# Layer 0 adjacency mask moved from a PE matmul into a Pool add on the relu term, with the mask re-encoded and the Pool loop regrouped

A Trainium2 kernel in raw Bass, reviewed for correctness before it was run.

## The reference

~~~python
import numpy as np
import jax
import jax.numpy as jnp
def _softmax(x, axis=-1):
    return jax.nn.softmax(x, axis=axis)
def _gelu(x):
    return jax.nn.gelu(x, approximate=True)
def _silu(x):
    return jax.nn.silu(x)
def _sigmoid(x):
    return jax.nn.sigmoid(x)
def _layernorm(x, axis=-1, eps=1e-05):
    m = jnp.mean(x, axis=axis, keepdims=True)
    v = jnp.var(x, axis=axis, keepdims=True)
    return (x - m) / jnp.sqrt(v + eps)
def _scatter_add(tgt, idx, src, axis=0):
    return tgt.at[idx].add(src)
def _segment_sum(src, seg, n):
    return jax.ops.segment_sum(src, seg, n)
kernel_name = 'mk_adj_preln_d4_adj_r2_65c21f'
def setup_inputs(seed: int=0):
    np.random.seed(seed)
    _w = jnp.asarray
    def _rec_inputs():
        import jax
        import jax.numpy as jnp
        _gk = jax.random.key(seed)
        x = -0.000929 + 1 * jax.random.normal(jax.random.fold_in(_gk, 1), (4096, 128), jnp.float32)
        _a = jax.random.bernoulli(jax.random.fold_in(_gk, 2), 0.00195312, (4096, 4096))
        _a = jnp.logical_or(_a, jnp.swapaxes(_a, -1, -2))
        _a = jnp.logical_or(_a, jnp.eye(4096, dtype=bool))
        adj = _a.astype(jnp.int32)
        return (x, adj)
    x, adj = _rec_inputs()
    def _L0_gnn_setup():
        import jax, jax.numpy as jnp
        import numpy as np
        NEG_BIG = -9000000000000000.0
        LEAKY_SLOPE = 0.2
        key = jax.random.key(seed)
        k1, k2, k3 = jax.random.split(key, 3)
        N, M, D = (4096, 4096, 128)
        qs = jax.random.normal(k1, (N, D), dtype=jnp.float32)
        ks = jax.random.normal(k2, (M, D), dtype=jnp.float32)
        HpGraph_e_k = jax.random.randint(k3, (N, M), 0, 2, dtype=jnp.int32)
        return {'qs': qs, 'ks': ks, 'HpGraph_e_k': HpGraph_e_k}
    _L0_gnn_all = _L0_gnn_setup()
    _L0_gnn_in = {k: v for k, v in _L0_gnn_all.items() if k in ('ks',)}
    del _L0_gnn_all
    def _L1_gnn_setup():
        import jax, jax.numpy as jnp
        import numpy as np
        N, IN_DIM, OUT_DIM, H = (2048, 128, 128, 4)
        HEAD_DIM = OUT_DIM // H
        NEG_SLOPE = 0.2
        key = jax.random.key(seed)
        k1, k2, k3, k4, k5 = jax.random.split(key, 5)
        x = jax.random.normal(k1, (N, IN_DIM), dtype=jnp.float32)
        adj = jax.random.randint(k2, (N, N), 0, 2, dtype=jnp.int32)
        W = jax.random.normal(k3, (OUT_DIM, IN_DIM), dtype=jnp.float32) * (1.0 / np.sqrt(IN_DIM))
        attn_src = jax.random.normal(k4, (1, H, HEAD_DIM), dtype=jnp.float32) * 0.1
        attn_dst = jax.random.normal(k5, (1, H, HEAD_DIM), dtype=jnp.float32) * 0.1
        return {'x': x, 'adj': adj, 'W': W, 'attn_src': attn_src, 'attn_dst': attn_dst}
    _L1_gnn_all = _L1_gnn_setup()
    _L1_gnn_in = {k: v for k, v in _L1_gnn_all.items() if k in ('W', 'attn_src', 'attn_dst')}
    del _L1_gnn_all
    def _L2_gnn_setup():
        import jax, jax.numpy as jnp
        import numpy as np
        ALPHA = 0.2
        NEG_INF = -9000000000000000.0
        key = jax.random.key(seed)
        k1, k2, k3, k4 = jax.random.split(key, 4)
        N, F_IN, F_OUT = (4096, 128, 128)
        h = jax.random.normal(k1, (N, F_IN), dtype=jnp.float32)
        adj = jax.random.randint(k2, (N, N), 0, 2, dtype=jnp.int32)
        W = jax.random.normal(k3, (F_IN, F_OUT), dtype=jnp.float32) * (1.414 / np.sqrt(F_IN))
        a = jax.random.normal(k4, (2 * F_OUT, 1), dtype=jnp.float32) * (1.414 / np.sqrt(2 * F_OUT))
        return {'h': h, 'adj': adj, 'W': W, 'a': a}
    _L2_gnn_all = _L2_gnn_setup()
    _L2_gnn_in = {k: v for k, v in _L2_gnn_all.items() if k in ('W', 'a')}
    del _L2_gnn_all
    def _L3_gnn_setup():
        import jax, jax.numpy as jnp
        import numpy as np
        NEG_INF = -9000000000000000.0
        ALPHA = 0.2
        key = jax.random.key(seed)
        k1, k2, k3, k4 = jax.random.split(key, 4)
        N, F_IN, H, D = (4096, 128, 4, 32)
        h = jax.random.normal(k1, (N, F_IN), dtype=jnp.float32)
        adj = jax.random.randint(k2, (N, N), 0, 2, dtype=jnp.int32)
        W = jax.random.normal(k3, (F_IN, H * D), dtype=jnp.float32) * (1.0 / np.sqrt(F_IN))
        a = jax.random.normal(k4, (1, H, 2 * D), dtype=jnp.float32)
        return {'h': h, 'adj': adj, 'W': W, 'a': a}
    _L3_gnn_all = _L3_gnn_setup()
    _L3_gnn_in = {k: v for k, v in _L3_gnn_all.items() if k in ('W', 'a')}
    del _L3_gnn_all
    return {'x': x, 'adj': adj, 'L0_gnn_ks': _L0_gnn_in['ks'], 'L1_gnn_W': _L1_gnn_in['W'], 'L1_gnn_attn_src': _L1_gnn_in['attn_src'], 'L1_gnn_attn_dst': _L1_gnn_in['attn_dst'], 'L2_gnn_W': _L2_gnn_in['W'], 'L2_gnn_a': _L2_gnn_in['a'], 'L3_gnn_W': _L3_gnn_in['W'], 'L3_gnn_a': _L3_gnn_in['a']}
def reference(x, adj, L0_gnn_ks, L1_gnn_W, L1_gnn_attn_src, L1_gnn_attn_dst, L2_gnn_W, L2_gnn_a, L3_gnn_W, L3_gnn_a):
    import jax
    import jax.numpy as jnp
    def _L0_gnn_ref(qs, ks, HpGraph_e_k):
        import jax, jax.numpy as jnp
        import numpy as np
        NEG_BIG = -9000000000000000.0
        LEAKY_SLOPE = 0.2
        scores = jnp.einsum('nd,md->nm', qs, ks)
        scores = jax.nn.leaky_relu(scores, negative_slope=LEAKY_SLOPE)
        scores = jnp.where(HpGraph_e_k > 0, scores, NEG_BIG)
        attn = jax.nn.softmax(scores, axis=1)
        return jnp.einsum('nm,md->nd', attn, ks)
    def _L1_gnn_ref(x, adj, W, attn_src, attn_dst):
        import jax, jax.numpy as jnp
        import numpy as np
        N, IN_DIM, OUT_DIM, H = (2048, 128, 128, 4)
        HEAD_DIM = OUT_DIM // H
        NEG_SLOPE = 0.2
        n = x.shape[0]
        h = (x @ W.T).reshape(n, H, HEAD_DIM)
        e_src = jnp.sum(h * attn_src, axis=-1)
        e_dst = jnp.sum(h * attn_dst, axis=-1)
        e = e_src[:, None, :] + e_dst[None, :, :]
        e = jax.nn.leaky_relu(e, negative_slope=NEG_SLOPE)
        e = jnp.where((adj == 0)[:, :, None], -jnp.inf, e)
        alpha = jax.nn.softmax(e, axis=1)
        out = jnp.einsum('ijh,jhd->ihd', alpha, h)
        return out.reshape(n, -1)
    def _L2_gnn_ref(h, adj, W, a):
        import jax, jax.numpy as jnp
        import numpy as np
        ALPHA = 0.2
        NEG_INF = -9000000000000000.0
        Wh = h @ W
        F_out = W.shape[1]
        e_src = Wh @ a[:F_out, 0]
        e_dst = Wh @ a[F_out:, 0]
        e = jax.nn.leaky_relu(e_src[:, None] + e_dst[None, :], negative_slope=ALPHA)
        attention = jax.nn.softmax(jnp.where(adj > 0, e, NEG_INF), axis=1)
        h_prime = attention @ Wh
        return h_prime
    def _L3_gnn_ref(h, adj, W, a):
        import jax, jax.numpy as jnp
        import numpy as np
        NEG_INF = -9000000000000000.0
        ALPHA = 0.2
        N = h.shape[0]
        H = a.shape[1]
        D = a.shape[2] // 2
        Wh = (h @ W).reshape(N, H, D)
        a_src = a[0, :, :D]
        a_dst = a[0, :, D:]
        s_src = jnp.einsum('nhd,hd->nh', Wh, a_src)
        s_dst = jnp.einsum('nhd,hd->nh', Wh, a_dst)
        e = s_src[:, None, :] + s_dst[None, :, :]
        e = jnp.where(e >= 0, e, ALPHA * e)
        e = jnp.where(adj[:, :, None] > 0, e, NEG_INF)
        attention = jax.nn.softmax(e, axis=1)
        h_prime = jnp.einsum('ijh,jhd->ihd', attention, Wh)
        return jax.nn.elu(h_prime.reshape(N, H * D))
    h = jnp.maximum(_layernorm(x, axis=-1), 0.0)
    x = x + _L0_gnn_ref(h, L0_gnn_ks, adj)
    h = jnp.maximum(_layernorm(x, axis=-1), 0.0)
    x = x + _L1_gnn_ref(h, adj, L1_gnn_W, L1_gnn_attn_src, L1_gnn_attn_dst)
    h = jnp.maximum(_layernorm(x, axis=-1), 0.0)
    x = x + _L2_gnn_ref(h, adj, L2_gnn_W, L2_gnn_a)
    h = jnp.maximum(_layernorm(x, axis=-1), 0.0)
    x = x + _L3_gnn_ref(h, adj, L3_gnn_W, L3_gnn_a)
    return x
_drawn_inputs = setup_inputs
def setup_inputs(seed=0):
    import zlib
    import numpy as np
    out = dict(_drawn_inputs(seed))
    spreads = {}
    factors = {'L1_gnn_attn_src': 6.687, 'L1_gnn_attn_dst': 2.682}
    for name, (base, spread) in spreads.items():
        noise = np.random.default_rng([zlib.crc32(name.encode()), seed]).standard_normal(out[name].shape)
        drawn = base * np.exp(spread * noise) if base else spread * noise
        out[name] = jnp.asarray(drawn.astype(out[name].dtype))
    for name, factor in factors.items():
        out[name] = (out[name] * factor).astype(out[name].dtype)
    return out
~~~

## The kernel before

This version passed the check below.

Parts that the change does not touch are left out, as marked.

~~~python
from contextlib import ExitStack
import concourse.bass as bass
from concourse import mybir
F32 = mybir.dt.float32
BF16 = mybir.dt.bfloat16
I32 = mybir.dt.int32
U8 = mybir.dt.uint8
BYTES = {F32: 4, I32: 4, BF16: 2, U8: 1}
ALU = mybir.AluOpType
ACT = mybir.ActivationFunctionType
AX_X = mybir.AxisListType.X
RMAX = bass.bass_isa.ReduceOp.max
N, D, P = 4096, 128, 128
NT = N // P
CH = 512
NC = N // CH
Q = CH // P
EPS = 1e-5
SLOPE = 0.2
BIG = 2.0 ** 100
STEEP = 1e30
RING = 8
ON_ACT = [k for k in range(NT) if k % 16 not in (2, 5, 8, 11, 14)]
ALONE = [k for k in range(NT) if k not in ON_ACT]
GATES = len(ON_ACT) // 2
REDUCE_AT = 10
STATS_AT = 26
STAT_TILES = 8
RESTS = 3
PIECES = 4
LAG = 2
HEADS = {1: 4, 2: 1, 3: 4}
def per(a, b):
    return a // b
def live(t):
    return not isinstance(t, int) or 0 <= t < NT
def lagging(t, ch, lag):
    return (t - 1, ch - lag) if ch >= lag else (t - 2, ch - lag + NC)
def v_after(a, least):
    return not isinstance(a, int) or a >= least
def held(eng, a):
# ... lines 42 to 52 left out
def kernel_body(nc, x, adj, ks, w1, a1_src, a1_dst, w2, a2, w3, a3, out, layers=4):
    ctx = ExitStack()
    with ctx:
# ... lines 56 to 60 left out
            size *= BYTES[dtype]
            if at is None:
                at = top[0]
                top[0] = (at + size + 31) // 32 * 32
            return nc.alloc_sbuf_tensor_at(name, shape, dtype, offset=at)
        def place_bytes(name, shape, dtype):
            b = place(name, shape[:-1] + [shape[-1] * BYTES[dtype]], U8)
            return b, b[(slice(None),) * len(shape)].bitcast(dtype)
        def run(view, at, n, dtype):
            return view[(slice(None),) * (len(view.shape) - 1) + (bass.ds(at, n * BYTES[dtype]),)].bitcast(dtype)
        def sem(name):
            return ctx.enter_context(nc.semaphore(name))
        x_sb = place("x_sb", [P, NT, D], F32)
        ident = place("ident", [P, P], F32)
        identb = place("identb", [P, P], BF16)
        big_ident = place("big_ident", [P, P], BF16)
        ones_col = place("ones_col", [P, 1], F32)
        minus_half = place("minus_half", [P, STAT_TILES], F32)
        minus_one = place("minus_one", [P, 2 * Q], F32)
        w_ext = {L: place(f"w_ext{L}", [P, D + 2 * HEADS[L]], F32) for L in HEADS}
        warm = place("warm", [P, 2 * len(HEADS)], F32)
        stats = place("stats", [P, NT, 6], F32)
        mean = place("mean", [P, NT], F32)
        rstd = place("rstd", [P, NT], F32)
        st_tmp = place("st_tmp", [P, 7, STAT_TILES], F32)
        stat_const = place("stat_const", [P, 3, STAT_TILES], F32)
        phase = top[0]
        ks_T = place("ks_T", [P, N], F32)
        ks_nat = place("ks_nat", [P, NT, D], F32)
        adj_in = place("adj_in", [P, 2, N], I32)
        mask = place("mask", [P, 2, N], BF16)
        relu4 = place("relu4", [P, 4, CH], F32)
        score = place("score", [P, 2, N], F32)
        prob_T = place("prob_T", [P, 4, CH], F32)
        adjT_out = place("adjT_out", [P, 2, NT, P], BF16)
        h_T = place("h_T", [P, N], F32)
        h_tile = place("h_tile", [P, 2, P], F32)
        norm0 = place("norm0", [P, 2, Q, D], F32)
# ... lines 99 to 108 left out
        TROW = max(Shape(h).row for h in HEADS.values())
        WMAX = max(Shape(h).w for h in HEADS.values())
# ... lines 111 to 148 left out
        ps = ctx.enter_context(nc.psum_tensor("ps", [P, 8 * CH], F32))
        ps_b = ps[:, :].bitcast(BF16)
        adjT_d = nc.dram_tensor("adjT_d", [NT, P, NT * P], BF16).ap()
        s_d = {L: nc.dram_tensor(f"s_d{L}", [HEADS[L], N], F32).ap() for L in HEADS}
        loaded = {n: sem(f"loaded_{n}") for n in ("w", "a")}
        x_loaded = [sem(f"x_loaded{i}") for i in range(PIECES)]
        ks_loaded = [sem(f"ks_loaded{i}") for i in range(PIECES)]
        set_up = sem("set_up")
        w_turned = sem("w_turned")
        w_copied = sem("w_copied")
        wa_ready = sem("wa_ready")
        w_done = sem("w_done")
        ks_turned = sem("ks_turned")
        ks_copied = sem("ks_copied")
        adj_loaded = [sem("adj_loaded0"), sem("adj_loaded1")]
        mask_ready = sem("mask_ready")
        h_tile_ready = sem("h_tile_ready")
        s_ready = sem("s_ready")
        relu_ready = sem("relu_ready")
        score_ready = sem("score_ready")
        neg_ready = sem("neg_ready")
        p_ready = sem("p_ready")
        turned = sem("turned")
        prob_ready = sem("prob_ready")
        prob_used = sem("prob_used")
        mt_turned = sem("mt_turned")
        mt_copied = sem("mt_copied")
        adjT_stored = [sem("adjT_stored0"), sem("adjT_stored1")]
        x_ready = {L: sem(f"x_ready{L}") for L in range(4)}
        row_step = sem("row_step")
        stored = sem("stored")
        block = ctx.enter_context(nc.Block())
        ig_of = lambda L, m: per(m, Shape(HEADS[L]).pairs)
        S = {}
        for L in [0] + list(HEADS):
# ... lines 184 to 190 left out
        X_DONE = {0: NT, **{L: NC * Shape(h).pairs for L, h in HEADS.items()}}
# ... lines 192 to 219 left out
        def layer_dma(sp, L):
            s, c = S[L], Shape(HEADS[L])
            def load_adjT(ig, parity):
                sp.dma_start(adjT[:, :, parity * NT * P:(parity + 1) * NT * P],
                             adjT_d[bass.ds(ig * Q, Q)].rearrange("q p c -> p q c")).then_inc(s["adjT_in"], 16)
            def load_s(m):
                ig = ig_of(L, m)
# ... lines 227 to 230 left out
                src = s_d[L][bass.ds(rows, n), bass.ds(ig * CH, CH)]
                sp.dma_start(s_bc[:, bass.ds(slot * CH, n * CH)].rearrange("p (h c) -> p h c", h=n), src.partition_broadcast(P)).then_inc(s["s_bc_in"], 16)
            sp.wait_ge(x_ready[L - 1], X_DONE[L - 1])
            sp.wait_ge(s["s_row_copied"], 1)
# ... lines 235 to 258 left out
        def _(sp):
# ... lines 260 to 268 left out
            for i, w in enumerate((w1, w2, w3)):
                sp.dma_start(w_in[:, i, :], w).then_inc(loaded["w"], 16)
            sp.wait_ge(set_up, 5)
            n = 0
            for h in range(4):
# ... lines 274 to 282 left out
            load_adj(1, 1)
            def step(t, parity, more=True):
                if more:
                    sp.wait_ge(mask_ready, (t + 1) * NC)
                    load_adj(t + 2, parity)
                sp.wait_ge(mt_copied, (t + 1) * NC)
                sp.dma_start(adjT_d[bass.ds(t, 1)].rearrange("a p c -> (a p) c"),
                             adjT_out[:, parity].rearrange("p t c -> p (t c)")).then_inc(adjT_stored[parity], 16)
# ... lines 291 to 305 left out
            else:
                with sp.Fori(0, NC, 1) as g:
                    sp.wait_ge(tail["y"], g + 1)
                    sp.dma_start(out[bass.ds(g * CH, CH), :].rearrange("(t p) d -> p t d", p=P),
                                 x_sb[:, bass.ds(g * Q, Q), :]).then_inc(stored, 16)
                sp.wait_ge(stored, 16 * NC)
        STATS = 10
        def row_stats(pool, L, i, t, n):
            s = S[L]
            k = [0]
# ... lines 316 to 318 left out
            def wait():
                pool.wait_ge(s["stat_step"], i * STATS + k[0])
            at = bass.ds(t, n)
            pool.wait_ge(s["stat"], t + n)
            me, mo, ve, vo = (stats[:, at, j] for j in (1, 4, 2, 5))
            t0, t1, t2, t3, t4, t5, veps = (st_tmp[:, j, 0:n] for j in range(7))
# ... lines 325 to 340 left out
        def layer_pool(pool, L):
            s, c = S[L], Shape(HEADS[L])
            H, dh, w = c.H, c.dh, c.w
            if L == 1:
                layer0_stored(pool)
            nc.gpsimd.memset(wh_view(0, NT, c)[:, :, :, dh], 1.0).then_inc(s["ones"], 1)
            pool.wait_ge(s["d_max"], 1)
            nc.gpsimd.partition_all_reduce(d_top[:, 0:H], d_max[:, 0:H], P, RMAX).then_inc(s["d_top"], 1)
            def last_part(g, slot):
                pool.wait_ge(s["mid"], g + 1)
                nc.gpsimd.tensor_tensor(table_view(g, 2, c), prod_view(rest, slot, c), table_view(g, 1, c),
                                        ALU.subtract).then_inc(s["table"], 1)
# ... lines 353 to 364 left out
            STEPS = (4 if c.split else 5) + (L != 3)
            def combine(m, ig, h):
                k = [0]
                def wait():
                    pool.wait_ge(s["pool_step"], m * STEPS + k[0])
                def step(ins):
                    k[0] += 1
# ... lines 372 to 374 left out
                tt = nc.gpsimd.tensor_tensor
                pool.wait_ge(s["reduced"], 2 * (m + 1))
                fs = f_sum
                if not c.split:
# ... lines 379 to 390 left out
                if L == 3:
                    dst = o_all[:, bass.ds(ig * Q, Q), cols].rearrange("p q (h d) -> p q h d", h=nh)
                    tt(dst, tb[:, :, :, 0:dh], rb, ALU.mult).then_inc(x_ready[L], 1)
                else:
                    step(tt(ta[:, :, :, 0:dh], tb[:, :, :, 0:dh], rb, ALU.mult))
                    wait()
                    xv = x_sb[:, bass.ds(ig * Q, Q), cols].rearrange("p q (h d) -> p q h d", h=nh)
                    tt(xv, xv, ta[:, :, :, 0:dh], ALU.add).then_inc(x_ready[L], 1)
                pool.wait_ge(x_ready[L], m + 1)
                assert k[0] == STEPS
            with pool.Fori(0, NC, 1) as ig:
                for p in range(c.pairs):
                    combine(ig * c.pairs + p, ig, p * 2)
                if L < 3:
                    row_stats(pool, L + 1, ig, ig * Q, Q)
        @block.gpsimd
        def _(pool):
            nc.gpsimd.memset(ident[:, :], 0.0).then_inc(set_up, 1)
            nc.gpsimd.memset(ones_col[:, :], 1.0).then_inc(set_up, 1)
            nc.gpsimd.memset(minus_half[:, :], -0.5).then_inc(set_up, 1)
            nc.gpsimd.memset(a_blk[:, :, :], 0.0).then_inc(set_up, 1)
            nc.gpsimd.memset(minus_one[:, :], -1.0).then_inc(set_up, 1)
            for j, value in enumerate((0.5, 1.0 / D, EPS)):
                nc.gpsimd.memset(stat_const[:, j, :], value).then_inc(set_up, 1)
            pool.wait_ge(set_up, 8)
            nc.gpsimd.affine_select(out=ident[:, :], in_=ident[:, :], compare_op=ALU.not_equal, fill=1.0,
                                    base=0, pattern=[[-1, P]], channel_multiplier=1).then_inc(set_up, 1)
            pool.wait_ge(set_up, 9)
            nc.gpsimd.tensor_copy(identb[:, :], ident[:, :]).then_inc(set_up, 1)
            nc.gpsimd.tensor_scalar(big_ident[:, :], ident[:, :], BIG, 0.0, ALU.mult, ALU.add).then_inc(set_up, 1)
            for i in range(NT // STAT_TILES):
                row_stats(pool, 0, i, i * STAT_TILES, STAT_TILES)
            def step(t, parity):
                pool.wait_ge(s_ready, t * NC)
                nc.gpsimd.tensor_copy(h_tile[:, 1 - parity, :], h_T[:, bass.ds((t + 1) * P, P)]
                                      ).then_inc(h_tile_ready, 1)
                if v_after(t, 2):
                    row_stats(pool, 1, t - 2, t - 2, 1)
            pool.wait_ge(S[0]["h_done"], NC)
            nc.gpsimd.tensor_copy(h_tile[:, 0, :], h_T[:, 0:P]).then_inc(h_tile_ready, 1)
            for t in range(3):
                step(t, t % 2)
            with pool.Fori(1, NT // 2 - 1, 1) as t_at:
                t = t_at * 2 + 1
                step(t, 1)
                step(t + 1, 0)
            for t in range(NT - 3, NT):
                row_stats(pool, 1, t, t, 1)
            for L in HEADS:
                if L >= layers:
                    break
                layer_pool(pool, L)
        def h_relu(act, L):
            s = S[L]
            if L == 1:
                layer0_stored(act)
            def group(g, parity):
                act.wait_ge(s["h_turned"], g + 1)
                if L == 0:
                    dst = h_T[:, bass.ds(g * CH, CH)]
                else:
                    dst = h_grp[:, parity, :]
                    if v_after(g, 2):
                        act.wait_ge(s["proj"], g - 1)
                nc.scalar.activation(dst, ps[:, parity * CH:(parity + 1) * CH], ACT.Relu).then_inc(s["h_done"], 1)
                if L and v_after(g, 1):
                    copy_wh(g - 1, 1 - parity)
            def copy_wh(g, parity):
                c = Shape(HEADS[L])
                act.wait_ge(s["proj"], g + 1)
                src = ps[:, (2 + 2 * parity) * CH:(4 + 2 * parity) * CH].rearrange("p (q c) -> p q c", q=Q)
                nc.scalar.copy(wh_view(g * Q, Q, c)[:, :, :, 0:c.dh],
# ... lines 463 to 467 left out
        def load_function(L, i, function):
            at = 2 * (L - 1) + i
            nc.scalar.activation(warm[:, at:at + 1], ones_col[:, :], function)
        def layer_act(act, L):
            s, c = S[L], Shape(HEADS[L])
            H, w = c.H, c.w
            n = NT * H
            load_function(L, 0, ACT.Exp)
            h_relu(act, L)
            act.wait_ge(s["s_row_turned"], 1)
            nc.scalar.copy(s_row[0:n, :], ps[0:n, 6 * CH:6 * CH + P]).then_inc(s["s_row_copied"], 1)
            act.wait_ge(s["rel"], 1)
            nc.scalar.activation(ef[:, 0, 0:n], d_rel[:, 0:n], ACT.Exp).then_inc(s["ef"], 1)
            nc.scalar.activation(ef[:, 1, 0:n], d_rel[:, 0:n], ACT.Exp, scale=SLOPE).then_inc(s["ef"], 1)
            act.wait_ge(s["rel"], 3)
            nc.scalar.activation(ab[:, :, 0:n], s_lim[:, :, 0:n], ACT.Exp).then_inc(s["ef"], 1)
            load_function(L, 1, ACT.Sigmoid)
            def high(g, parity):
                act.wait_ge(s["prod"], 2 * (g + 1))
                nc.scalar.copy(table_view(g, 0, c), prod_view(prod, parity, c)).then_inc(s["hi"], 1)
            def middle(g, slot):
                act.wait_ge(s["r1"], g + 1)
                nc.scalar.copy(table_view(g, 1, c), prod_view(rest, slot, c)).then_inc(s["mid"], 1)
            for g in range(NC + 1):
                if g < NC:
                    high(g, g % 2)
                if g > 0:
                    middle(g - 1, (g - 1) % RESTS)
            act.wait_ge(s["neg"], 3 if c.split else 2)
            def sweep(row, h, gi, sw, flip):
                for i, k in enumerate(ON_ACT):
                    if v_after(sw, 1) or i >= GATES:
                        act.wait_ge(s["gate_used"], gi + i + 1 - GATES)
                    at = h + k * H
                    nc.scalar.activation(gates[:, i % GATES, :], row, ACT.Sigmoid,
                                         bias=steep_d[:, 1 if flip else 0, at:at + 1],
                                         scale=-STEEP if flip else STEEP).then_inc(s["gate"], 1)
            def pair(m, parity):
                act.wait_ge(s["s_bc_in"], 16 * (m + 1))
                for hf in range(2):
                    sw = m * 2 + hf
                    sweep(s_row_of(c, parity, hf), head_of(c, parity, hf), held(act, sw * len(ON_ACT)), sw, c.split and hf)
            each_pair(act, c, pair)
        @block.scalar
        def _(act):
            for g in range(NC):
                act.wait_ge(ks_turned, g + 1)
                nc.scalar.copy(ks_T[:, g * CH:(g + 1) * CH], ps[:, (g % 2) * CH:(g % 2 + 1) * CH]).then_inc(ks_copied, 1)
            h_relu(act, 0)
            act.wait_ge(set_up, 11)
            def step(t, parity, scores=True, probs=True):
                v, vp = t - 1, 1 - parity
                first = isinstance(t, int)
                for ch in range(NC):
                    if probs:
                        nv = v * NC + ch
                        if ch == 0:
                            act.wait_ge(neg_ready, v + 1)
                            if v_after(v, 1):
                                act.wait_ge(row_step, 3 * v - 2)
                        sl = score[:, vp, ch * CH:(ch + 1) * CH]
                        nc.scalar.activation(sl, sl, ACT.Exp, bias=neg_max[:, vp:vp + 1],
                                             accum_out=row_sum[:, vp, ch:ch + 1]).then_inc(p_ready, 1)
                    if scores:
                        n = t * NC + ch
                        act.wait_ge(s_ready, n + 1)
                        if not first or n >= 4:
                            act.wait_ge(score_ready, n - 3)
                        nc.scalar.activation(relu4[:, ch % 4, :], ps[:, (ch % 4) * CH:(ch % 4 + 1) * CH], ACT.Relu,
                                             scale=1.0 / SLOPE - 1.0).then_inc(relu_ready, 1)
                        act.wait_ge(mt_turned, n + 1)
                        if ch == 0 and (not first or t >= 2):
                            act.wait_ge(adjT_stored[parity], 16 * per(t, 2))
                        mt = ps_b[:, 4 * 2 * CH:4 * 2 * CH + CH]
                        nc.scalar.activation(adjT_out[:, parity, ch * Q:(ch + 1) * Q, :].rearrange("p t c -> p (t c)"),
                                             mt, ACT.Identity, bias=ones_col[:, 0:1]).then_inc(mt_copied, 1)
            step(0, 0, probs=False)
            step(1, 1)
            with act.Fori(1, NT // 2, 1) as t_at:
                t = t_at * 2
                step(t, 0)
                step(t + 1, 1)
            step(NT, 0, scores=False)
            for L in HEADS:
                if L >= layers:
                    break
                layer_act(act, L)
            if layers == 4:
                for g in range(NC):
                    act.wait_ge(tail["neg"], g + 1)
                    o = group_rows(o_all, g)
                    nc.scalar.activation(o, o, ACT.Exp).then_inc(tail["exp"], 1)
        def tile_stats(dve, L, t, n):
            for k in range(n):
                nc.vector.bn_stats(stats[:, bass.ds(t + k, 1), :].rearrange("p a b -> p (a b)"),
                                   x_sb[:, bass.ds(t + k, 1), :].rearrange("p a b -> p (a b)")).then_inc(S[L]["stat"], 1)
        def layer_norm(dve, L):
            s = S[L]
# ... lines 566 to 568 left out
            def group(g, parity):
# ... lines 570 to 573 left out
                for q in range(Q):
                    t = g * Q + q
                    nc.vector.tensor_scalar(buf[:, parity, q, :], x_sb[:, bass.ds(t, 1), :].rearrange("p a b -> p (a b)"),
                                            mean[:, bass.ds(t, 1)], rstd[:, bass.ds(t, 1)],
                                            ALU.subtract, ALU.mult).then_inc(s["normed"], 1)
                if L and v_after(g, 2):
                    after_projection(g - 2, parity)
# ... lines 581 to 600 left out
        def elu_sum(dve, g):
# ... lines 602 to 604 left out
            nc.vector.scalar_tensor_tensor(out=xv, in0=group_rows(o_all, g), scalar=-1.0, in1=xv,
                                           op0=ALU.add, op1=ALU.add).then_inc(tail["y"], 1)
        def layer_dve(dve, L):
            s, c = S[L], Shape(HEADS[L])
# ... lines 609 to 614 left out
            sv, dv = (sd[:, e, 0:n].rearrange("p (h t) -> p t h", h=H) for e in range(2))
            nc.vector.tensor_scalar(flat(neg_d[:, 0:n]), dv, -1.0, None, ALU.mult).then_inc(s["neg"], 1)
            nc.vector.tensor_scalar(flat(steep_d[:, 0, 0:n]), dv, STEEP, None, ALU.mult).then_inc(s["neg"], 1)
            if c.split:
                nc.vector.tensor_scalar(flat(steep_d[:, 1, 0:n]), dv, -STEEP, None, ALU.mult).then_inc(s["neg"], 1)
            dve.wait_ge(s["d_top"], 1)
            tb = d_top[:, 0:H].unsqueeze(1).to_broadcast([P, NT, H])
            nc.vector.tensor_tensor(flat(d_rel[:, 0:n]), dv, tb, ALU.subtract).then_inc(s["rel"], 1)
            nc.vector.tensor_tensor(flat(s_top[:, 0:n]), sv, tb, ALU.add).then_inc(s["s_top"], 1)
            dve.wait_ge(s["s_top"], 1)
            nc.vector.tensor_scalar(s_lim[:, 0, 0:n], s_top[:, 0:n], 1.0 - SLOPE, 0.0, ALU.mult, ALU.min).then_inc(s["rel"], 1)
            nc.vector.tensor_scalar(s_lim[:, 1, 0:n], s_top[:, 0:n], SLOPE - 1.0, 0.0, ALU.mult, ALU.min).then_inc(s["rel"], 1)
            def product(g, parity):
                pv = prod[:, parity, 0:Q * H * 2 * w].rearrange("p (t h e w) -> p t h e w", t=Q, h=H, e=2)
# ... lines 629 to 632 left out
                for e in range(2):
                    nc.vector.tensor_tensor(
                        pv[:, :, :, e, :], wh_view(g * Q, Q, c),
                        efv[:, e, bass.ds(g * Q, Q), :].unsqueeze(3).to_broadcast([P, Q, H, w]), ALU.mult).then_inc(s["prod"], 1)
            def first_rest(g, parity, slot):
                dve.wait_ge(s["hi"], g + 1)
                if g >= RESTS:
# ... lines 640 to 672 left out
            def reduce(m, parity, hf):
# ... lines 674 to 677 left out
                if c.split:
                    src = ps[:, hf * 4 * CH:(hf + 1) * 4 * CH].rearrange("p (q c) -> p q c", q=Q)[:, :, 0:3 * w]
                    nc.vector.tensor_reduce(red[:, hf, 0:Q * w].rearrange("p (q w) -> p q w", q=Q),
                                            src.rearrange("p q (s w) -> p q w s", s=3), AX_X, ALU.add).then_inc(s["reduced"], 1)
                    return
                if hf:
# ... lines 684 to 688 left out
                nc.vector.tensor_reduce(red[:, hf, 0:Q * 2 * w].rearrange("p (q e w) -> p q e w", q=Q, e=2),
                                        src.rearrange("p q (e s w) -> p q e w s", e=2, s=3), AX_X, ALU.add).then_inc(s["reduced"], 1)
            def pair(m, parity):
                dve.wait_ge(s["s_bc_in"], 16 * (m + 1))
# ... lines 693 to 716 left out
        def _(dve):
            for i in range(PIECES):
                dve.wait_ge(x_loaded[i], 16)
                tile_stats(dve, 0, i * NT // PIECES, NT // PIECES)
            layer_norm(dve, 0)
            dve.wait_ge(w_turned, 1)
            nc.vector.tensor_copy(w_turn[:, :, :].rearrange("p a b -> p (a b)"), ps[:, 6 * CH:6 * CH + 3 * P]).then_inc(w_copied, 1)
            dve.wait_ge(wa_ready, 1)
            for i, L in enumerate(HEADS):
                w = w_turn[:, 0, :] if i == 0 else w_in[:, i, :]
                nc.vector.tensor_copy(w_ext[L][:, 0:D], w).then_inc(w_done, 1)
                nc.vector.tensor_copy(w_ext[L][:, D:D + 2 * HEADS[L]],
                                      ps[:, 7 * CH + 8 * i:7 * CH + 8 * i + 2 * HEADS[L]]).then_inc(w_done, 1)
            def cast(t, parity, ch):
                nc.vector.tensor_scalar(mask[:, parity, ch * CH:(ch + 1) * CH], adj_in[:, parity, ch * CH:(ch + 1) * CH],
                                        0.0, -1.0, ALU.is_gt, ALU.add).then_inc(mask_ready, 1)
            def update(v, parity, last=False):
                dve.wait_ge(p_ready, (v + 1) * NC)
                nc.vector.tensor_reduce(den0[:, parity:parity + 1], row_sum[:, parity, :], AX_X, ALU.add).then_inc(row_step, 1)
                done = 3 * v + 2 - last
                dve.wait_ge(row_step, done + 1)
                nc.vector.reciprocal(rden0[:, parity:parity + 1], den0[:, parity:parity + 1]).then_inc(row_step, 1)
                dve.wait_ge(row_step, done + 2)
                dve.wait_ge(prob_used, (v + 1) * NC)
                xv = x_sb[:, bass.ds(v, 1), :].rearrange("p a d -> p (a d)")
                nc.vector.scalar_tensor_tensor(out=xv, in0=ps[:, 7 * CH:7 * CH + D],
                                               scalar=rden0[:, parity:parity + 1], in1=xv,
                                               op0=ALU.mult, op1=ALU.add).then_inc(x_ready[0], 1)
            def step(t, parity):
                scores, nxt = live(t), live(t + 1)
                for ch in range(NC if live(t - 1) or scores else LAG):
                    if ch == LAG + 1 and live(t - 2):
                        update(t - 2, parity)
                    if nxt and ch == 0:
                        dve.wait_ge(adj_loaded[1 - parity], 16 * (per(t + 1, 2) + 1))
                    if nxt and v_after(t, 1):
                        dve.wait_ge(mt_turned, (t - 1) * NC + ch + 1)
                    if scores:
                        if v_after(t, 2) and ch == 0:
                            dve.wait_ge(turned, (t - 1) * NC - LAG)
                        if v_after(t, 2) and ch == NC - LAG:
                            dve.wait_ge(turned, (t - 1) * NC)
                        dve.wait_ge(relu_ready, t * NC + ch + 1)
                    if nxt:
                        cast(t + 1, 1 - parity, ch)
                    if scores:
                        nc.vector.tensor_tensor_reduce(
                            out=score[:, parity, ch * CH:(ch + 1) * CH], in0=ps[:, (ch % 4) * CH:(ch % 4 + 1) * CH],
                            in1=relu4[:, ch % 4, :], scale=SLOPE, scalar=-3e38, op0=ALU.add, op1=ALU.max,
                            accum_out=row_max[:, parity, ch:ch + 1]).then_inc(score_ready, 1)
                    v, cc = lagging(t, ch, LAG)
                    if live(v):
                        nv = v * NC + cc
                        dve.wait_ge(turned, nv + 1)
                        if v_after(nv, 4):
                            dve.wait_ge(prob_used, nv - 3)
                        nc.vector.tensor_copy(prob_T[:, cc % 4, :], ps[:, (5 + cc % 2) * CH:(6 + cc % 2) * CH]).then_inc(prob_ready, 1)
                    if ch == LAG + 3 and live(t - 2):
                        dve.wait_ge(x_ready[0], t - 1)
                        tile_stats(dve, 1, t - 2, 1)
                if scores:
# ... lines 778 to 782 left out
                    nc.vector.tensor_scalar(neg_max[:, parity:parity + 1], row_top[:, parity:parity + 1], -1.0, None,
                                            ALU.mult).then_inc(neg_ready, 1)
            def top_count(t):
                return t + 1 if isinstance(t, int) and t < 2 else 3 * t - 1
# ... lines 787 to 811 left out
        def h_turn(pe, L):
# ... lines 813 to 837 left out
            if L:
# ... lines 839 to 841 left out
                nc.tensor.transpose(ps[0:n, 6 * CH:6 * CH + P], sd[:, 0, 0:n],
                                    ident[:, :]).then_inc(s["s_row_turned"], 1)
        def layer_pe(pe, L):
            s, c = S[L], Shape(HEADS[L])
            w = c.w
            pe.wait_ge(s["proj_sd"], NC)
            def sweep(head, gi, ni, mask_at, parity, hf, start_up):
                for k in range(NT):
# ... lines 850 to 864 left out
                    else:
# ... lines 866 to 868 left out
                        for q in range(Q):
                            at = 2 * hf * CH + q * 2 * P
                            last = nc.tensor.matmul(ps[:, at:at + 6 * w], steps[:, slot, q * P:(q + 1) * P], rows,
                                                    start=start and q % 2 == 0, stop=False, skip_group_check=True)
                            if by_mask:
                                at = (4 + 2 * parity) * CH + q * 2 * P
                                mk = run(adjT_b[:, q], mask_at + k * P * 2, P, BF16)
                                last = nc.tensor.matmul(ps[:, at:at + 6 * w], mk, both[:, :, 1, :],
                                                        start=start and q % 2 == 0, stop=False, skip_group_check=True)
                    last.then_inc(s["step_used"], 1)
            def pair(m, parity):
                pe.wait_ge(s["adjT_in"], 16 * (ig_of(L, m) + 1))
                for hf in range(2):
                    sw = m * 2 + hf
                    if v_after(sw, 2):
                        pe.wait_ge(s["reduced"], sw - 1)
                    sweep(head_of(c, parity, hf), held(pe, sw * len(ON_ACT)), held(pe, sw * len(ALONE)),
                          held(pe, adjT_half(c, m, parity, hf)), parity, hf, isinstance(m, int) and m * 2 + hf < (2 if c.split else 1))
            each_pair(pe, c, pair)
        @block.tensor
        def _(pe):
            pe.wait_ge(set_up, 11)
            for g in range(NC):
                if g % (NC // PIECES) == 0:
                    pe.wait_ge(ks_loaded[g // (NC // PIECES)], 16)
                if g >= 2:
                    pe.wait_ge(ks_copied, g - 1)
                for q in range(Q):
                    last = nc.tensor.transpose(ps[:, (g % 2) * CH + q * P:(g % 2) * CH + (q + 1) * P],
                                               ks_nat[:, g * Q + q, :], ident[:, :])
                last.then_inc(ks_turned, 1)
            pe.wait_ge(ks_copied, NC)
            h_turn(pe, 0)
            pe.wait_ge(loaded["w"], 48)
            for i in range(3):
                last = nc.tensor.transpose(ps[:, 6 * CH + i * P:6 * CH + (i + 1) * P], w_in[:, i, :], ident[:, :])
            last.then_inc(w_turned, 1)
            pe.wait_ge(w_copied, 1)
            pe.wait_ge(loaded["a"], 16 * 18)
            for i in range(3):
                w = w_in[:, 0, :] if i == 0 else w_turn[:, i, :]
                last = nc.tensor.matmul(ps[:, 7 * CH + 8 * i:7 * CH + 8 * i + 8], w, a_blk[:, i, :], start=True, stop=True,
                                        skip_group_check=True)
            last.then_inc(wa_ready, 1)
            pe.wait_ge(S[0]["h_done"], NC)
            pe.wait_ge(w_done, 6)
            def step(t, parity):
                for ch in range(NC if live(t - 1) or live(t) else LAG + 1):
                    if live(t):
                        n = t * NC + ch
                        if ch == 0:
                            pe.wait_ge(h_tile_ready, t + 1)
                        if v_after(n, 4):
                            pe.wait_ge(score_ready, n - 3)
                        pe.wait_ge(mask_ready, n + 1)
                        bank = ps[:, (ch % 4) * CH:(ch % 4 + 1) * CH]
                        nc.tensor.matmul(bank, h_tile[:, parity, :], ks_T[:, ch * CH:(ch + 1) * CH], start=True, stop=False)
                        nc.tensor.matmul(bank, big_ident[:, :], mask[:, parity, ch * CH:(ch + 1) * CH],
                                         start=False, stop=True).then_inc(s_ready, 1)
                        if v_after(n, 1):
                            pe.wait_ge(mt_copied, n)
                        for q in range(Q):
                            at = 4 * 2 * CH + q * P
                            last = nc.tensor.transpose(ps_b[:, at:at + P],
                                                       mask[:, parity, ch * CH + q * P:ch * CH + (q + 1) * P], identb[:, :])
                        last.then_inc(mt_turned, 1)
                    v, cc = lagging(t, ch, LAG)
                    if live(v):
                        nv, vp = v * NC + cc, (parity + (ch >= LAG)) % 2
                        pe.wait_ge(p_ready, nv + 1)
                        if v_after(nv, 2):
                            pe.wait_ge(prob_ready, nv - 1)
                        for q in range(Q):
                            at = (5 + cc % 2) * CH + q * P
                            last = nc.tensor.transpose(ps[:, at:at + P],
                                                       score[:, vp, cc * CH + q * P:cc * CH + (q + 1) * P], ident[:, :])
                        last.then_inc(turned, 1)
                    v, cc = lagging(t, ch, LAG + 1)
# ... lines 947 to 970 left out
_INS = ["x", "adj", "L0_gnn_ks", "L1_gnn_W", "L1_gnn_attn_src", "L1_gnn_attn_dst", "L2_gnn_W", "L2_gnn_a",
        "L3_gnn_W", "L3_gnn_a"]
LAYERS = 4
def kernel(**inputs):
# ... lines 975 to 980 left out
    for name in _INS:
        a = _np.ascontiguousarray(inputs[name])
        arrays[f"in_{name}_dram"] = a
        args.append(nc.dram_tensor(f"in_{name}_dram", a.shape, _mybir.dt.from_np(a.dtype), kind="ExternalInput").ap())
    args.append(nc.dram_tensor("out_0_dram", (N, D), F32, kind="ExternalOutput").ap())
# ... lines 986 to 989 left out
~~~

## The change

Layer 0 used to apply the mask with a second matmul, `big_ident` times a -1/0 mask, accumulated onto each score bank. The mask is now stored directly as -2^100 or zero, and Pool adds it in place to the `relu4` slot that the DVE later adds to the raw score. This takes one 512-column matmul per chunk off the PE and lets the score matmul start before the mask is cast. A new semaphore `masked` carries the hand-over from Pool to DVE, and the transposed adjacency is recovered as 0/1 by scaling with `1.0 / BIG`.

~~~diff
--- before.py
+++ after.py
@@ -72,9 +72,8 @@
             return ctx.enter_context(nc.semaphore(name))
         x_sb = place("x_sb", [P, NT, D], F32)
         ident = place("ident", [P, P], F32)
         identb = place("identb", [P, P], BF16)
-        big_ident = place("big_ident", [P, P], BF16)
         ones_col = place("ones_col", [P, 1], F32)
         minus_half = place("minus_half", [P, STAT_TILES], F32)
         minus_one = place("minus_one", [P, 2 * Q], F32)
         w_ext = {L: place(f"w_ext{L}", [P, D + 2 * HEADS[L]], F32) for L in HEADS}
@@ -164,8 +163,9 @@
         mask_ready = sem("mask_ready")
         h_tile_ready = sem("h_tile_ready")
         s_ready = sem("s_ready")
         relu_ready = sem("relu_ready")
+        masked = sem("masked")
         score_ready = sem("score_ready")
         neg_ready = sem("neg_ready")
         p_ready = sem("p_ready")
         turned = sem("turned")
@@ -416,26 +416,33 @@
             nc.gpsimd.affine_select(out=ident[:, :], in_=ident[:, :], compare_op=ALU.not_equal, fill=1.0,
                                     base=0, pattern=[[-1, P]], channel_multiplier=1).then_inc(set_up, 1)
             pool.wait_ge(set_up, 9)
             nc.gpsimd.tensor_copy(identb[:, :], ident[:, :]).then_inc(set_up, 1)
-            nc.gpsimd.tensor_scalar(big_ident[:, :], ident[:, :], BIG, 0.0, ALU.mult, ALU.add).then_inc(set_up, 1)
             for i in range(NT // STAT_TILES):
                 row_stats(pool, 0, i, i * STAT_TILES, STAT_TILES)
             def step(t, parity):
-                pool.wait_ge(s_ready, t * NC)
-                nc.gpsimd.tensor_copy(h_tile[:, 1 - parity, :], h_T[:, bass.ds((t + 1) * P, P)]
-                                      ).then_inc(h_tile_ready, 1)
-                if v_after(t, 2):
-                    row_stats(pool, 1, t - 2, t - 2, 1)
+                for ch in range(NC):
+                    n = t * NC + ch
+                    pool.wait_ge(mask_ready, n + 1)
+                    pool.wait_ge(relu_ready, n + 1)
+                    slot = relu4[:, ch % 4, :]
+                    nc.gpsimd.tensor_tensor(slot, slot, mask[:, parity, ch * CH:(ch + 1) * CH], ALU.add).then_inc(masked, 1)
+                    if ch == 0 and live(t + 1):
+                        nc.gpsimd.tensor_copy(h_tile[:, 1 - parity, :], h_T[:, bass.ds((t + 1) * P, P)]
+                                              ).then_inc(h_tile_ready, 1)
+                    if ch == NC - 2 and v_after(t, 2):
+                        row_stats(pool, 1, t - 2, t - 2, 1)
             pool.wait_ge(S[0]["h_done"], NC)
             nc.gpsimd.tensor_copy(h_tile[:, 0, :], h_T[:, 0:P]).then_inc(h_tile_ready, 1)
-            for t in range(3):
+            for t in range(2):
                 step(t, t % 2)
             with pool.Fori(1, NT // 2 - 1, 1) as t_at:
-                t = t_at * 2 + 1
-                step(t, 1)
-                step(t + 1, 0)
-            for t in range(NT - 3, NT):
+                t = t_at * 2
+                step(t, 0)
+                step(t + 1, 1)
+            for t in range(NT - 2, NT):
+                step(t, t % 2)
+            for t in range(NT - 2, NT):
                 row_stats(pool, 1, t, t, 1)
             for L in HEADS:
                 if L >= layers:
                     break
@@ -513,9 +520,9 @@
             for g in range(NC):
                 act.wait_ge(ks_turned, g + 1)
                 nc.scalar.copy(ks_T[:, g * CH:(g + 1) * CH], ps[:, (g % 2) * CH:(g % 2 + 1) * CH]).then_inc(ks_copied, 1)
             h_relu(act, 0)
-            act.wait_ge(set_up, 11)
+            act.wait_ge(set_up, 10)
             def step(t, parity, scores=True, probs=True):
                 v, vp = t - 1, 1 - parity
                 first = isinstance(t, int)
                 for ch in range(NC):
@@ -539,9 +546,10 @@
                         if ch == 0 and (not first or t >= 2):
                             act.wait_ge(adjT_stored[parity], 16 * per(t, 2))
                         mt = ps_b[:, 4 * 2 * CH:4 * 2 * CH + CH]
                         nc.scalar.activation(adjT_out[:, parity, ch * Q:(ch + 1) * Q, :].rearrange("p t c -> p (t c)"),
-                                             mt, ACT.Identity, bias=ones_col[:, 0:1]).then_inc(mt_copied, 1)
+                                             mt, ACT.Identity, bias=ones_col[:, 0:1],
+                                             scale=1.0 / BIG).then_inc(mt_copied, 1)
             step(0, 0, probs=False)
             step(1, 1)
             with act.Fori(1, NT // 2, 1) as t_at:
                 t = t_at * 2
@@ -728,9 +736,9 @@
                 nc.vector.tensor_copy(w_ext[L][:, D:D + 2 * HEADS[L]],
                                       ps[:, 7 * CH + 8 * i:7 * CH + 8 * i + 2 * HEADS[L]]).then_inc(w_done, 1)
             def cast(t, parity, ch):
                 nc.vector.tensor_scalar(mask[:, parity, ch * CH:(ch + 1) * CH], adj_in[:, parity, ch * CH:(ch + 1) * CH],
-                                        0.0, -1.0, ALU.is_gt, ALU.add).then_inc(mask_ready, 1)
+                                        0.0, -BIG, ALU.is_le, ALU.mult).then_inc(mask_ready, 1)
             def update(v, parity, last=False):
                 dve.wait_ge(p_ready, (v + 1) * NC)
                 nc.vector.tensor_reduce(den0[:, parity:parity + 1], row_sum[:, parity, :], AX_X, ALU.add).then_inc(row_step, 1)
                 done = 3 * v + 2 - last
@@ -755,9 +763,9 @@
                         if v_after(t, 2) and ch == 0:
                             dve.wait_ge(turned, (t - 1) * NC - LAG)
                         if v_after(t, 2) and ch == NC - LAG:
                             dve.wait_ge(turned, (t - 1) * NC)
-                        dve.wait_ge(relu_ready, t * NC + ch + 1)
+                        dve.wait_ge(masked, t * NC + ch + 1)
                     if nxt:
                         cast(t + 1, 1 - parity, ch)
                     if scores:
                         nc.vector.tensor_tensor_reduce(
@@ -886,9 +894,9 @@
                           held(pe, adjT_half(c, m, parity, hf)), parity, hf, isinstance(m, int) and m * 2 + hf < (2 if c.split else 1))
             each_pair(pe, c, pair)
         @block.tensor
         def _(pe):
-            pe.wait_ge(set_up, 11)
+            pe.wait_ge(set_up, 10)
             for g in range(NC):
                 if g % (NC // PIECES) == 0:
                     pe.wait_ge(ks_loaded[g // (NC // PIECES)], 16)
                 if g >= 2:
@@ -919,13 +927,12 @@
                         if ch == 0:
                             pe.wait_ge(h_tile_ready, t + 1)
                         if v_after(n, 4):
                             pe.wait_ge(score_ready, n - 3)
+                        bank = ps[:, (ch % 4) * CH:(ch % 4 + 1) * CH]
+                        nc.tensor.matmul(bank, h_tile[:, parity, :], ks_T[:, ch * CH:(ch + 1) * CH],
+                                         start=True, stop=True).then_inc(s_ready, 1)
                         pe.wait_ge(mask_ready, n + 1)
-                        bank = ps[:, (ch % 4) * CH:(ch % 4 + 1) * CH]
-                        nc.tensor.matmul(bank, h_tile[:, parity, :], ks_T[:, ch * CH:(ch + 1) * CH], start=True, stop=False)
-                        nc.tensor.matmul(bank, big_ident[:, :], mask[:, parity, ch * CH:(ch + 1) * CH],
-                                         start=False, stop=True).then_inc(s_ready, 1)
                         if v_after(n, 1):
                             pe.wait_ge(mt_copied, n)
                         for q in range(Q):
                             at = 4 * 2 * CH + q * P
~~~

## The check

The check is the build for the chip, then a run in the instruction-level simulator with its race detector on. The run must end, and the outputs must be finite and agree with the reference within bounds. The ways it can end:

A. it passes
B. a data race: two accesses to the same memory (SBUF, PSUM or DRAM) that nothing orders, a PSUM bank conflict among them
C. a semaphore race: a wait that different increments can meet, or an increment or clear that is not ordered with a wait and can change what the wait sees
D. deadlock or hang: instructions wait on each other for ever, whether the build finds the cycle, the simulator stops, or the run times out
E. NaN or inf turns up in an output or on the way
F. wrong values: finite, but they differ from the reference by more than the check allows
G. a read of memory that was never written or still holds another tile's data, or an access out of bounds
H. the build refuses the kernel: no space, an operand or instruction that the hardware rules do not allow, or a check of the builder such as low-precision accumulation
I. the chip stops the program with an error

## The review, before the run

**relu4 slots.** ACT writes slot ch%4 and increments `relu_ready`. Pool waits `relu_ready, n + 1` and rewrites the slot in place. DVE reads it after `dve.wait_ge(masked, t * NC + ch + 1)`. ACT reuses the slot for chunk n+4 after `score_ready, n - 3`, which is n+1 in the old numbering. That DVE read follows Pool's write, so the ring is closed.

**mask buffer.** Pool is a new reader, so the cast of tile t+1 must not overwrite tile t-1 under it. The old guard `mt_turned` covers only the PE. In DVE `step` the `masked` wait stands before `cast(t + 1, ...)`. Reaching t*NC+ch+1 means Pool has passed tile t-1 completely. Pool's own read is guarded by `mask_ready, n + 1`. Safe.

**h_tile.** The wait `s_ready, t * NC` is gone. The copy of tile t+1 now follows `relu_ready` >= t*NC+1, which ACT gives only after `s_ready` >= t*NC+1. PE has then finished every matmul of tile t-1, the last user of that half. Safe.

**PSUM banks 0–3.** PE writes, then ACT reads after `s_ready`. DVE reads after `masked`, hence after ACT. PE rewrites after `score_ready, n - 3`. The mask wait now follows the score matmul but still precedes the transposes that read the mask. The single matmul has `start=True, stop=True`.

**Counts.**
- `set_up` is 5+3 memsets, then `affine_select` (9) and `identb` (10). PE and ACT wait 10, and SP waits 5.
- Pool steps are 0–1 static, 2–29 in the loop (t_at 1..14) and 30–31 static. `masked` reaches 256, which is DVE's last wait.
- `h_tile_ready` is 1 plus steps 0..30, so 32. `live(t + 1)` drops the last.
- `row_stats` for layer 1 covers 0..27 in the loop, 28 and 29 in the last two steps, and 30 and 31 after. Each runs once. The loop's first index, 2·1-2, is 0 and stays in bounds.

**Deadlock.** This is the least trusted place, because Pool is now inside the DVE's critical loop. At (t, 6) Pool first issues `masked` for chunk 6, then waits in `row_stats` for the statistics of tile t-2. DVE gives them at (t, 5), which needs only `masked` through chunk 5. DVE's `update(t - 2)` at chunk 3 needs `prob_used` of tile t-2, chunk 7. PE does that at (t, 2), after DVE's copy at (t, 1). PE at (t, 5) needs the score of (t, 1), masks cast one step earlier, and ACT's exp at (t, 3). None needs Pool beyond chunk 6. Had `row_stats` stood before the chunk 5 add, the cycle would close. At chunk 6 it does not.

**Overlay with layers 1–3.** Pool's reads of `mask` and `relu4` precede DVE's reductions, and layer 1 writers follow those through `x_ready`, `normed` or Pool's own `stat` waits. Removing `big_ident` only frees 256 bytes per partition.

**Numerics.** `is_le` times -BIG gives -2^100 or -0, and 2^100 is exact in bf16. A masked term is s + (relu - 2^100) = -2^100, and the SLOPE scale and exp turn it to 0. An edge keeps s + relu(4s). Every row has a self loop, so its maximum is a real score. The transposed copy gives -2^100·2^-100+1 = 0, or 1 for an edge, both exact.

**Operands.** A Pool `tensor_tensor` on mixed fp32 and bf16 matches the existing call in `last_part`, if `table_view` is bf16 there. In-place Pool adds exist in `combine`. All operands are in SBUF, which fits the Trainium skill's "GPSIMD Engine Reference", where Pool has no PSUM access.

**Left over.** A use of `big_ident` or a `set_up` wait of 11 in the omitted lines would break the build or hang. Nothing visible points to one.

Chances: A 89%, B 3%, C 1%, D 3%, E 0.5%, F 1.5%, G 0.5%, H 1%, I 0.5%.

Forecast: A.

## The result

The version passed the check.

## Which parts matter

Each of these was run through the same check:

- the change without its part at lines 424 to 517 (from `pool.wait_ge(s_ready, t * NC)`) of the kernel before: deadlocked ("DeadlockException: Deadlock detected! / simulate(): machine quiescent with 41 timeline(s) still parked — deadlock: /   core 0 I-1348: parked on SemWait { wait: SyncWait { sync_type: semaphore, id: 110, ant_name: Some("set_up"), wait_mode: sem_ge_imm, wait_value: Some(11), wait_reg: None }, receive_overhead_ns: 4 }")
- the change without its part at lines 732 to 759 (from `0.0, -1.0, ALU.is_gt, ALU.add).then_inc(mask_ready, 1)`) of the kernel before: failed with a data race ("RaceCondition: Single-core race (core 0) / WRITE(relu4_68) without proper synchronization with prior op READ(relu4_68) which is DVE instruction #81, but this WRITE is only synchronized with DVE instructions through #72. / Prior Instruction I-3794 : DVE TENSOR_TENSOR_REDUCE_ADD_MAX out=[dt.float32@score_69_set:[[8192, 128], [1, 512]], dt.float32@row_max_75_set:[[16, 128], [1, 1]]] in=[dt.float32@ps_set:[[4096, 128], [1, 512]], dt.float32@relu4_68_set:[[2048, 128], [1, 512]], -300000000000000000000000000000000000000, 0.2] isa_opcode=174 verify=True op_name")

## Why

**relu4 hand-over.** Three engines now touch each slot. ACT writes it and increments `relu_ready`. Pool rewrites it in place after `pool.wait_ge(relu_ready, n + 1)`. DVE reads it after `dve.wait_ge(masked, t * NC + ch + 1)`. ACT reuses the slot after `act.wait_ge(score_ready, n - 3)`, that is, after the DVE read of chunk n-4.

The small slip is leaving DVE on `relu_ready`, which was enough while ACT was the only writer. The run without the part at lines 732 to 759 did that and raced: "WRITE(relu4_68) without proper synchronization with prior op READ(relu4_68)", the read being a DVE `TENSOR_TENSOR_REDUCE_ADD_MAX`. The message does not name the writing engine. By the waits it is Pool's add, because ACT's write is held by `score_ready`, while nothing in that version holds Pool's add behind the read.

**set_up count.** Dropping the `big_ident` instruction drops one increment. Five memsets, three `stat_const` memsets, `affine_select` and `identb` make 10, and ACT and PE now wait for 10. The run without the part at lines 424 to 517 put back `act.wait_ge(set_up, 11)` and parked on `set_up` with `wait_value: Some(11)`. In code order, Pool's ten increments stand at the head of its block, and ACT's wait comes after `h_relu(act, 0)`. That is no cycle: the eleventh increment does not exist. The same version also lacked Pool's add, so nothing incremented `masked`; the printed line shows only the `set_up` wait.

**mask reuse.** Pool is a new reader of `mask`. `cast(t + 1, ...)` overwrites the half that held tile t-1. In DVE's `step` the `masked` wait stands before the cast, and t*NC+ch+1 increments mean Pool has finished all of tile t-1. DVE's wait at chunk 7 of step t-1 had already asked for t*NC, so tile t-1 is covered even before step t's own wait. `mt_turned` alone would not be enough, since it speaks only for PE (not run).

**h_tile.** The old `s_ready, t * NC` wait is replaced by a longer chain. Pool copies tile t+1 after `relu_ready` reaches t*NC+1. ACT gives that after `s_ready` reaches t*NC+1, and PE by then is past every matmul of tile t-1, the last to use that half.

**row_stats place.** At chunk 6 of step t, Pool issues its add and then waits for `stat` of tile t-2. DVE issues that `bn_stats` at chunk 5, after its `masked` wait for chunk 5, so it needs nothing Pool has yet to issue. With `ch == NC - 4`, Pool would wait for the statistics before its chunk 5 add, while DVE waited for that add before the statistics: a cycle (not run).

**Trips.** Steps 0–1, 2–29 (t_at 1 to 14) and 30–31 give 256 `masked` increments, 32 `h_tile_ready` increments with the first copy, and, with the calls for 30 and 31 after them, layer 1 statistics 0 to 31 once each and in order.

**Numbers.** A masked slot becomes -2^100 in fp32 and about -2.5e29 after `SLOPE`, so its exp is zero. `scale=1.0 / BIG` with bias 1 restores exact 0 or 1.

**Not settled.** The encoding and the DVE wait were left out together, and the race came first, so the encoding has no run of its own. No run leaves out the `scale=1.0 / BIG` or the PE reordering. The SBUF overlay with later layers rests on lines left out and on the pass.

## On a chip

The pass says nothing of speed: the Trainium skill's "GPSIMD Engine Reference" puts two-input elementwise work on Pool at roughly half the Vector engine's rate, and Pool's add now stands between ACT and DVE on every chunk. That page also says Pool shares SBUF interfaces with VectorE, so the cast, if it runs in a 2-port mode, could block the add. No chip run is shown.

## The review in hindsight

The forecast was right. Three steps decided it: the relu4 ring traced through all three engines, the `set_up` recount to 10, and the chunk-by-chunk trace of `row_stats` against DVE's `tile_stats`. The runs with parts left out confirm the first two: the DVE wait on `masked` and the lowered ACT wait are both needed. The trace behind "the least trusted place" was sound: the passing run did not deadlock there, though no run moves `row_stats` to another chunk.

One statement was firmer than its support. "Pool's reads of `mask` and `relu4` precede DVE's reductions, and layer 1 writers follow those" depends on where the later layers' buffers sit, and those placements are in lines left out. The pass bears it out, but it should have been marked as an inference, as the review did for the `table_view` dtype.

## What to carry to other kernels

When a new in-place stage is put between a producer and a consumer, move the consumer's wait to the new stage's semaphore; left on the producer's, it raced here. When an instruction that increments a shared counter is deleted, recount the increments and check every wait on it against the new count. Here the waits for 11 became 10, while SP's wait for 5 and Pool's for 8 and 9 stayed as they were; one wait left at 11 with 10 increments could not be met.
